# Shorter end of the edge-message GNN kernel: last two node tiles finished as one batch, spill counts read before the main loop, padding chunks skipped

A Trainium2 kernel in raw Bass, reviewed for correctness before it was run.

## The reference

~~~python
import numpy as np
import jax
import jax.numpy as jnp
def _softmax(x, axis=-1):
    return jax.nn.softmax(x, axis=axis)
def _gelu(x):
    return jax.nn.gelu(x, approximate=True)
def _silu(x):
    return jax.nn.silu(x)
def _sigmoid(x):
    return jax.nn.sigmoid(x)
def _layernorm(x, axis=-1, eps=1e-05):
    m = jnp.mean(x, axis=axis, keepdims=True)
    v = jnp.var(x, axis=axis, keepdims=True)
    return (x - m) / jnp.sqrt(v + eps)
def _scatter_add(tgt, idx, src, axis=0):
    return tgt.at[idx].add(src)
def _segment_sum(src, seg, n):
    return jax.ops.segment_sum(src, seg, n)
kernel_name = 'mk_gnn_resnorm_d1_gnn_r8_e9716a'
def setup_inputs(seed: int=0):
    np.random.seed(seed)
    _w = jnp.asarray
    def _rec_inputs():
        import jax
        import jax.numpy as jnp
        _gk = jax.random.key(seed)
        x = -0.000202 + 1 * jax.random.normal(jax.random.fold_in(_gk, 1), (6250, 128), jnp.float32)
        src = jax.random.randint(jax.random.fold_in(_gk, 2), (100000,), 0, 6250, jnp.int32)
        dst = jax.random.randint(jax.random.fold_in(_gk, 3), (100000,), 0, 6250, jnp.int32)
        _o = jnp.argsort(dst, stable=True)
        src = src[_o]
        dst = dst[_o]
        return (x, src, dst)
    x, src, dst = _rec_inputs()
    def _L0_gnn_setup():
        import jax, jax.numpy as jnp
        import numpy as np
        N_NODES = 6250
        N_EDGES = 100000
        IN_FEATS = 128
        OUT_FEATS = 128
        key = jax.random.key(seed)
        k_feat, k_src, k_dst, k_w1, k_w2, k_lw = jax.random.split(key, 6)
        feat = jax.random.normal(k_feat, (N_NODES, IN_FEATS), dtype=jnp.float32)
        src_idx = jax.random.randint(k_src, (N_EDGES,), 0, N_NODES, dtype=jnp.int64 if jax.config.jax_enable_x64 else jnp.int32)
        dst_idx = jax.random.randint(k_dst, (N_EDGES,), 0, N_NODES, dtype=jnp.int64 if jax.config.jax_enable_x64 else jnp.int32)
        w1_lim = float(np.sqrt(6.0 / (2 * IN_FEATS + IN_FEATS)))
        w2_lim = float(np.sqrt(6.0 / (IN_FEATS + OUT_FEATS)))
        lw_lim = float(np.sqrt(2.0) * np.sqrt(6.0 / (IN_FEATS + OUT_FEATS)))
        weight1 = jax.random.uniform(k_w1, (2 * IN_FEATS, IN_FEATS), jnp.float32, -w1_lim, w1_lim)
        weight2 = jax.random.uniform(k_w2, (IN_FEATS, OUT_FEATS), jnp.float32, -w2_lim, w2_lim)
        loop_weight = jax.random.uniform(k_lw, (IN_FEATS, OUT_FEATS), jnp.float32, -lw_lim, lw_lim)
        bias = jnp.zeros((OUT_FEATS,), dtype=jnp.float32)
        return {'feat': feat, 'src_idx': src_idx, 'dst_idx': dst_idx, 'weight1': weight1, 'weight2': weight2, 'loop_weight': loop_weight, 'bias': bias}
    _L0_gnn_all = _L0_gnn_setup()
    _L0_gnn_in = {k: v for k, v in _L0_gnn_all.items() if k in ('weight1', 'weight2', 'loop_weight', 'bias')}
    del _L0_gnn_all
    return {'x': x, 'src': src, 'dst': dst, 'L0_gnn_weight1': _L0_gnn_in['weight1'], 'L0_gnn_weight2': _L0_gnn_in['weight2'], 'L0_gnn_loop_weight': _L0_gnn_in['loop_weight'], 'L0_gnn_bias': _L0_gnn_in['bias']}
def reference(x, src, dst, L0_gnn_weight1, L0_gnn_weight2, L0_gnn_loop_weight, L0_gnn_bias):
    import jax
    import jax.numpy as jnp
    def _L0_gnn_ref(feat, src_idx, dst_idx, weight1, weight2, loop_weight, bias):
        import jax, jax.numpy as jnp
        import numpy as np
        N_NODES = 6250
        N_EDGES = 100000
        IN_FEATS = 128
        OUT_FEATS = 128
        feat_msg = jnp.concatenate([feat[src_idx], feat[dst_idx]], axis=-1)
        e_msg = jnp.matmul(jax.nn.relu(jnp.matmul(feat_msg, weight1)), weight2)
        rst = jax.ops.segment_sum(e_msg, dst_idx, num_segments=feat.shape[0])
        rst = rst + bias + jnp.matmul(feat, loop_weight)
        return rst
    x = _layernorm(x + _L0_gnn_ref(x, src, dst, L0_gnn_weight1, L0_gnn_weight2, L0_gnn_loop_weight, L0_gnn_bias), axis=-1)
    return x
_drawn_inputs = setup_inputs
def setup_inputs(seed=0):
    import zlib
    import numpy as np
    out = dict(_drawn_inputs(seed))
    spreads = {'L0_gnn_bias': (0.0, 0.742)}
    factors = {}
    for name, (base, spread) in spreads.items():
        noise = np.random.default_rng([zlib.crc32(name.encode()), seed]).standard_normal(out[name].shape)
        drawn = base * np.exp(spread * noise) if base else spread * noise
        out[name] = jnp.asarray(drawn.astype(out[name].dtype))
    for name, factor in factors.items():
        out[name] = (out[name] * factor).astype(out[name].dtype)
    return out
~~~

## The kernel before

This version passed the check below.

~~~python
from contextlib import ExitStack
import concourse.bass as bass
from concourse import mybir
P = 128
CH = 8
HC = CH // 2
LAG = 2
F32 = mybir.dt.float32
BF16 = mybir.dt.bfloat16
I32 = mybir.dt.int32
ALU = mybir.AluOpType
ACT = mybir.ActivationFunctionType
AX = mybir.AxisListType
EPS = 1e-5
def program(nc, x, src, dst, w1, w2, wl, bias, out, n_nodes, n_chunks):
    NG = dst.shape[1] // CH
    NI = NG // 2
    NT = out.shape[0] // P
    assert NG % 2 == 0 and NT == NI and NT > LAG and x.shape[0] >= NT * P + P and NG + 1 <= P
    with ExitStack() as ctx:
        def sb(name, shape, dt=F32):
            return ctx.enter_context(nc.sbuf_tensor(name, shape, dt))
        def bank(name):
            return ctx.enter_context(nc.psum_tensor(name, [P, HC, P], F32))
        def sem(name):
            return ctx.enter_context(nc.semaphore(name))
        src_all = sb("src_all", [P, CH * (NG + 2)], I32)
        dst_all = sb("dst_all", [P, CH * NG], I32)
        dloc = sb("dloc", [P, CH * (NG + 1)])
        src_now = sb("src_now", [P, 2, CH], I32)
        xg = sb("xg", [P, 2, CH, P])
        xgT = sb("xgT", [P, 2, HC, P])
        hot = sb("hot", [P, 2, CH, P])
        hotT = sb("hotT", [P, 2, HC, P], BF16)
        msg = sb("msg", [P, 2, HC, P])
        xwin = sb("xwin", [P, 2, P])
        xwinT = sb("xwinT", [P, P])
        bwin = sb("bwin", [P, 2, 3, P], BF16)
        brest = sb("brest", [P, P])
        xt = sb("xt", [P, P])
        xtT = sb("xtT", [P, P])
        ST = sb("ST", [P, x.shape[0]])
        ST_now = sb("ST_now", [P, P])
        base = sb("base", [P, NT, P])
        y = sb("y", [P, P])
        y_out = sb("y_out", [P, P])
        stats = sb("stats", [P, 6])
        mv = sb("mv", [P, 2])
        rstd = sb("rstd", [P, 2])
        w1s = sb("w1s", [P, 2, P])
        w2s = sb("w2s", [P, P])
        wls = sb("wls", [P, P])
        bias_row = sb("bias_row", [1, P])
        ones = sb("ones", [P, P])
        eps = sb("eps", [P, 1])
        ident = sb("ident", [P, P])
        iota = sb("iota", [P, P])
        before = sb("before", [P, P])
        lane = sb("lane", [P, 1], I32)
        ext = sb("ext", [P, 2, NG])
        col = sb("col", [P, 3])
        coli = sb("coli", [P, 3], I32)
        scaled = sb("scaled", [P, 4, NG + 1])
        START, SPILLED, SPILLED_BEFORE, LATE_BEFORE = range(4)
        table = sb("table", [1, NG + 1, 4], I32)
        pxT, phT, ppre = bank("pxT"), bank("phT"), [bank("ppre0"), bank("ppre1")]
        pS = bank("pS")
        pturn = bank("pturn")
        pprod = bank("pprod")
        piota = bank("piota")
        src_head_in, src_in, dst_in, w1_in, weights_in = (
            sem("src_head_in"), sem("src_in"), sem("dst_in"), sem("w1_in"), sem("weights_in"))
        cleared, consts_made, vec_consts_made, ST_cleared, iota_in_psum = (
            sem("cleared"), sem("consts_made"), sem("vec_consts_made"), sem("ST_cleared"), sem("iota_in_psum"))
        extremes, ext_turned, col_made, scaled_made, rows_made, table_made = (
            sem("extremes"), sem("ext_turned"), sem("col_made"), sem("scaled_made"), sem("rows_made"),
            sem("table_made"))
        src_staged, pool_turns, shifted = sem("src_staged"), sem("pool_turns"), sem("shifted")
        gathered = [[sem(f"gathered{b}{h}") for h in range(2)] for b in range(2)]
        win_in = [sem(f"win_in{b}") for b in range(2)]
        tile_in = sem("tile_in")
        x_turned, xT_copied = sem("x_turned"), sem("xT_copied")
        hot_made, hot_turned, hotT_copied = sem("hot_made"), sem("hot_turned"), sem("hotT_copied")
        turned, turn_copied = sem("turned"), sem("turn_copied")
        prod_made, prod_kept = sem("prod_made"), sem("prod_kept")
        bwin_parts, bwin_made = sem("bwin_parts"), sem("bwin_made")
        pre_made, relu_made, summed, added = sem("pre_made"), sem("relu_made"), sem("summed"), sem("added")
        ST_taken, stats_made, mv_made, root_made, rstd_made, y_normed, stored = (
            sem("ST_taken"), sem("stats_made"), sem("mv_made"), sem("root_made"), sem("rstd_made"),
            sem("y_normed"), sem("stored"))
        aggr_turns = sem("aggr_turns")
        def wait(eng, s, value):
            if not isinstance(value, int) or value > 0:
                eng.wait_ge(s, value)
        def turns(eng, step):
            for i in range(LAG + 1):
                step(i)
            with eng.Fori(LAG + 1, NI) as i:
                step(i)
        def behind(i, turn):
            return not isinstance(i, int) or i > turn
        def product(i, n):
            return (3 * i if isinstance(i, int) else 4 * i - LAG) + n
        PRODUCTS = 4 * NI - LAG
        def look_up(eng, g, what, top):
            return eng.value_load(table[0:1, bass.ds(g, 1), what:what + 1], min_val=0, max_val=top)
        def all_spilled(eng):
            return look_up(eng, NG, SPILLED_BEFORE, NG * NT)
        def spilled(eng, step):
            with eng.If(all_spilled(eng) > 0):
                with eng.Fori(0, NG) as g:
                    n = look_up(eng, g, SPILLED, NT)
                    with eng.If(n > 0):
                        t0 = look_up(eng, g, SPILLED_BEFORE, NG * NT)
                        first = look_up(eng, g, START, n_nodes)
                        with eng.Fori(0, n) as k:
                            step(t0 + k, g, nc.s_assert_within(first + P * (k + 1), P, n_nodes))
        def redone(eng, step):
            total = all_spilled(eng)
            late = look_up(eng, NG, LATE_BEFORE, NG)
            with eng.If(total + late > 0):
                with eng.Fori(0, NT) as tile:
                    step(tile, NT + tile, PRODUCTS + LAG + total + tile)
        block = ctx.enter_context(nc.Block())
        @block.sync
        def _(sp):
            head = 2 * CH
            sp.dma_start(src_all[:, 0:head], src[:, 0:head]).then_inc(src_head_in, 16)
            sp.dma_start(dst_all[:, :], dst).then_inc(dst_in, 16)
            sp.dma_start(src_all[:, head:], src[:, head:]).then_inc(src_in, 16)
            sp.wait_ge(table_made, 1)
            def load_window(b, start, turned_before):
                wait(sp, turned, turned_before)
                sp.dma_start(xwin[:, b, :], x[bass.ds(start, P), :]).then_inc(win_in[b], 16)
            def store(tile, k):
                sp.wait_ge(y_normed, k + 1)
                sp.dma_start(out[bass.ds(P * tile, P), :], y_out[:, :]).then_inc(stored, 16)
            def step(i):
                load_window(0, look_up(sp, 2 * i, START, n_nodes), 3 * (i - 1) + 1)
                if behind(i, 0):
                    wait(sp, prod_kept, product(i - 1, 1) + 1)
                sp.dma_start(xt[:, :], x[bass.ds(P * i, P), :]).then_inc(tile_in, 16)
                load_window(1, look_up(sp, 2 * i + 1, START, n_nodes), 3 * (i - 1) + 3)
                if behind(i, LAG):
                    store(i - LAG - 1, i - LAG - 1)
            turns(sp, step)
            store(NI - LAG - 1, NI - LAG - 1)
            spilled(sp, lambda t, g, start: load_window(0, start, 3 * NI + t))
            for tile in range(NT - LAG, NT):
                store(tile, tile)
            redone(sp, lambda tile, k, v: store(tile, k))
            sp.wait_ge(stored, 16 * NT)
            with sp.If(all_spilled(sp) + look_up(sp, NG, LATE_BEFORE, NG) > 0):
                sp.wait_ge(stored, 16 * 2 * NT)
        @block.gpsimd
        def _(pool):
            def gather(b, indices, x_turned_before, real=CH):
                wait(pool, x_turned, x_turned_before)
                pool.sem_inc(pool_turns, 1)
                for j in range(real):
                    count = 1 if j < real - 1 else CH - real + 1
                    pool.indirect_dma_start(
                        xg[:, b, j, :], None, x,
                        bass.IndirectOffsetOnAxis(ap=indices[:, j:j + 1], axis=0),
                    ).then_inc(gathered[b][j // HC], 16 * count)
            nc.gpsimd.memset(ident[:, :], 0.0).then_inc(cleared, 1)
            nc.gpsimd.memset(before[:, :], 1.0).then_inc(cleared, 1)
            nc.gpsimd.iota(iota[:, :], [[1, P]], base=0, channel_multiplier=0,
                           allow_small_or_imprecise_dtypes=True).then_inc(consts_made, 1)
            nc.gpsimd.iota(lane[:, :], [[0, 1]], base=0, channel_multiplier=1).then_inc(consts_made, 1)
            pool.wait_ge(cleared, 2)
            nc.gpsimd.affine_select(out=ident[:, :], in_=ident[:, :], compare_op=ALU.not_equal, fill=1.0,
                                    base=0, pattern=[[-1, P]], channel_multiplier=1).then_inc(consts_made, 1)
            nc.gpsimd.affine_select(out=before[:, :], in_=before[:, :], compare_op=ALU.is_gt, fill=0.0,
                                    base=0, pattern=[[1, P]], channel_multiplier=-1).then_inc(consts_made, 1)
            pool.wait_ge(src_head_in, 16)
            for b in range(2):
                gather(b, src_all[:, b * CH:(b + 1) * CH], 0)
            with pool.Fori(1, NI - 1) as i:
                for b in range(2):
                    pool.wait_ge(src_staged, 2 * i + b - 1)
                    gather(b, src_now[:, b, :], 2 * (2 * i + b - 1))
            for b in range(2):
                pool.wait_ge(src_staged, NG - 3 + b)
                gather(b, src_now[:, b, :], 2 * (NG - 3 + b), min(CH, n_chunks - CH * (NG - 2 + b)))
            pool.wait_ge(table_made, 1)
            def spilled_window(t, g, start):
                pool.wait_ge(src_staged, NG + t + 1)
                gather(0, src_now[:, 0, :], 2 * (NG + t))
            spilled(pool, spilled_window)
        @block.scalar
        def _(act):
            act.dma_start(w1s[:, :, :], w1.rearrange("(k p) f -> p k f", k=2)).then_inc(w1_in, 16)
            act.dma_start(wls[:, :], wl).then_inc(weights_in, 16)
            act.dma_start(bias_row[:, :], bias.rearrange("(a n) -> a n", a=1)).then_inc(weights_in, 16)
            act.dma_start(w2s[:, :], w2).then_inc(weights_in, 16)
            nc.scalar.preload_act_table(ACT.Sqrt)
            nc.scalar.memzero(ST[:, :]).then_inc(ST_cleared, 1)
            def copy_xT(u, h):
                wait(act, x_turned, u + 1)
                wait(act, pre_made, u - 1)
                nc.scalar.copy(xgT[:, h], pxT[:, :, :]).then_inc(xT_copied, 1)
            def relu(u, h):
                wait(act, pre_made, u + 1)
                wait(act, summed, u - 1)
                nc.scalar.activation(msg[:, h], ppre[h][:, :, :], ACT.Relu).then_inc(relu_made, 1)
            def copy_turned(v, to, products_before):
                wait(act, turned, v + 1)
                wait(act, prod_made, products_before)
                nc.scalar.copy(to[:, :], pturn[:, 0, :]).then_inc(turn_copied, 1)
            def root(k):
                wait(act, mv_made, k + 1)
                wait(act, y_normed, k)
                nc.scalar.activation(rstd[:, 0:1], mv[:, 1:2], ACT.Sqrt, bias=eps[:, 0:1]).then_inc(root_made, 1)
            def step(i):
                for b in range(2):
                    for h in range(2):
                        u = 4 * i + 2 * b + h
                        copy_xT(u, h)
                        if (b, h) == (0, 0):
                            copy_turned(3 * i, xwinT, product(i - 1, 2) + 1 if behind(i, 0) else 0)
                        elif (b, h) == (0, 1):
                            copy_turned(3 * i + 1, xtT, product(i - 1, 1) + 1 if behind(i, 0) else 0)
                        elif (b, h) == (1, 0):
                            copy_turned(3 * i + 2, xwinT, product(i, 0) + 1)
                        if behind(u, 0):
                            relu(u - 1, (h + 1) % 2)
                        if (b, h) == (0, 0) and behind(i, LAG):
                            root(i - LAG - 1)
            act.wait_ge(vec_consts_made, 2)
            turns(act, step)
            relu(2 * NG - 1, 1)
            root(NI - LAG - 1)
            def spilled_window(t, g, start):
                u = 2 * (NG + t)
                copy_xT(u, 0)
                copy_turned(3 * NI + t, xwinT, PRODUCTS + t)
                relu(u, 0)
                copy_xT(u + 1, 1)
                relu(u + 1, 1)
            act.wait_ge(table_made, 1)
            spilled(act, spilled_window)
            for tile in range(NT - LAG, NT):
                root(tile)
            redone(act, lambda tile, k, v: root(k))
        @block.tensor
        def _(pe):
            def turn_x(u, b, h, fills):
                pe.wait_ge(gathered[b][h], 16 * HC * fills)
                wait(pe, xT_copied, u)
                for j in range(HC):
                    last = nc.tensor.transpose(pxT[:, j, :], xg[:, b, h * HC + j, :], ident[:, :])
                last.then_inc(x_turned, 1)
            def turn_hot(u, b, h, made):
                wait(pe, hot_made, made)
                wait(pe, hotT_copied, u)
                for j in range(HC):
                    last = nc.tensor.transpose(phT[:, j, :], hot[:, b, h * HC + j, :], ident[:, :])
                last.then_inc(hot_turned, 1)
            def turn_small(v, tile, arrived, fills):
                wait(pe, arrived, 16 * fills)
                wait(pe, turn_copied, v)
                nc.tensor.transpose(pturn[:, 0, :], tile, ident[:, :]).then_inc(turned, 1)
            def window_product(n_turned, v):
                wait(pe, turn_copied, n_turned)
                wait(pe, prod_kept, v)
                nc.tensor.matmul(pprod[:, 0, :], xwinT[:, :], w1s[:, 1, :], start=True, stop=True).then_inc(prod_made, 1)
            def tile_product(n_turned, v):
                wait(pe, turn_copied, n_turned)
                wait(pe, prod_kept, v)
                nc.tensor.matmul(pprod[:, 0, :], xtT[:, :], wls[:, :], start=True, stop=False)
                nc.tensor.matmul(pprod[:, 0, :], ones[0:1, :], bias_row[:, :], start=False, stop=True
                                 ).then_inc(prod_made, 1)
            def sum_product(k, v):
                wait(pe, ST_taken, k + 1)
                wait(pe, prod_kept, v)
                nc.tensor.matmul(pprod[:, 0, :], ST_now[:, :], w2s[:, :], start=True, stop=True).then_inc(prod_made, 1)
            def pre(u, b, h, windows):
                wait(pe, xT_copied, u + 1)
                wait(pe, hotT_copied, u + 1)
                wait(pe, relu_made, u - 1)
                if h == 0:
                    wait(pe, bwin_made, windows)
                for j in range(HC):
                    nc.tensor.matmul(ppre[h][:, j, :], xgT[:, h, j, :], w1s[:, 0, :], start=True, stop=False)
                    for part in range(3):
                        last = nc.tensor.matmul(ppre[h][:, j, :], hotT[:, h, j, :], bwin[:, b, part, :],
                                                start=False, stop=(part == 2))
                last.then_inc(pre_made, 1)
            def sums(u, groups_before, b, h):
                wait(pe, relu_made, u + 1)
                if h == 0:
                    wait(pe, added, groups_before)
                for j in range(HC):
                    last = nc.tensor.matmul(pS[:, 0, :], msg[:, h, j, :], hot[:, b, h * HC + j, :],
                                            start=(h == 0 and j == 0), stop=(h == 1 and j == HC - 1))
                last.then_inc(summed, 1)
            pe.wait_ge(consts_made, 4)
            pe.wait_ge(dst_in, 16)
            pe.wait_ge(extremes, 2)
            for k in range(2):
                last = nc.tensor.transpose(phT[0:NG, k, :], ext[:, k, :], ident[:, :])
            last.then_inc(ext_turned, 1)
            turn_x(0, 0, 0, 1)
            pe.wait_ge(scaled_made, 4)
            for k in range(4):
                last = nc.tensor.matmul(ppre[0][:, k, 0:NG + 1], ones[0:NG, :], scaled[0:NG, k, :],
                                        start=True, stop=True)
            last.then_inc(rows_made, 1)
            pe.wait_ge(w1_in, 16)
            pe.wait_ge(weights_in, 48)
            def step(i):
                for b in range(2):
                    g = 2 * i + b
                    for h in range(2):
                        u = 2 * g + h
                        if behind(u, 0):
                            turn_x(u, b, h, i + 1)
                        turn_hot(u, b, h, u + 1)
                        if h == 0:
                            turn_small(3 * i + 2 * b, xwin[:, b, :], win_in[b], i + 1)
                        elif b == 0:
                            turn_small(3 * i + 1, xt[:, :], tile_in, i + 1)
                        if h == 0:
                            if behind(u, 0):
                                pre(u - 1, 1 - b, 1, None)
                            window_product(3 * i + 2 * b + 1, product(i, 2 * b))
                            if behind(u, 1):
                                sums(u - 2, g - 1, 1 - b, 0)
                        else:
                            pre(u - 1, b, 0, g + 1)
                            if b == 0:
                                tile_product(3 * i + 2, product(i, 1))
                            elif behind(i, LAG - 1):
                                sum_product(i - LAG, product(i, 3))
                            if behind(u, 1):
                                sums(u - 2, g - 1, 1 - b, 1)
            turns(pe, step)
            pre(2 * NG - 1, 1, 1, None)
            sums(2 * NG - 2, NG - 1, 1, 0)
            sums(2 * NG - 1, NG - 1, 1, 1)
            def spilled_window(t, g, start):
                u = 2 * (NG + t)
                turn_x(u, 0, 0, NI + t + 1)
                turn_hot(u, 0, 0, u + 2)
                turn_small(3 * NI + t, xwin[:, 0, :], win_in[0], NI + t + 1)
                window_product(3 * NI + t + 1, PRODUCTS + t)
                pre(u, 0, 0, NG + t + 1)
                turn_x(u + 1, 0, 1, NI + t + 1)
                turn_hot(u + 1, 0, 1, u + 3)
                pre(u + 1, 0, 1, None)
                sums(u, NG + t, 0, 0)
                sums(u + 1, NG + t, 0, 1)
            pe.wait_ge(table_made, 1)
            spilled(pe, spilled_window)
            total = all_spilled(pe)
            for n in range(LAG):
                sum_product(NT - LAG + n, PRODUCTS + n + total)
            redone(pe, lambda tile, k, v: sum_product(k, v))
        @block.vector
        def _(dve):
            nc.vector.memset(ones[:, :], 1.0).then_inc(vec_consts_made, 1)
            nc.vector.memset(eps[:, :], EPS).then_inc(vec_consts_made, 1)
            nc.vector.memset(dloc[:, CH * NG:], -1.0).then_inc(vec_consts_made, 1)
            dve.wait_ge(consts_made, 4)
            nc.vector.tensor_copy(piota[:, 0, :], iota[:, :]).then_inc(iota_in_psum, 1)
            nc.vector.tensor_scalar(coli[:, 2:3], lane[:, :], 1, 7, ALU.arith_shift_right, ALU.logical_shift_left
                                    ).then_inc(col_made, 1)
            dve.wait_ge(dst_in, 16)
            grouped = dst_all[:, :].rearrange("p (g j) -> p g j", j=CH)
            for k, op in enumerate((ALU.min, ALU.max)):
                nc.vector.tensor_reduce(ext[:, k, :], grouped, AX.X, op).then_inc(extremes, 1)
            dve.wait_ge(ext_turned, 1)
            for k, op in enumerate((ALU.min, ALU.max)):
                nc.vector.tensor_reduce(col[0:NG, k:k + 1], phT[0:NG, k, :], AX.X, op).then_inc(col_made, 1)
            dve.wait_ge(col_made, 3)
            least, greatest, late = (col[0:NG, k:k + 1] for k in range(3))
            nc.vector.tensor_tensor(coli[0:NG, 0:1], greatest, least, ALU.subtract).then_inc(col_made, 1)
            nc.vector.scalar_tensor_tensor(late, coli[0:NG, 2:3], float(-P * (LAG - 1)), least, ALU.add, ALU.is_gt
                                           ).then_inc(col_made, 1)
            dve.wait_ge(col_made, 5)
            nc.vector.tensor_scalar(coli[0:NG, 1:2], coli[0:NG, 0:1], 7, None, ALU.arith_shift_right
                                    ).then_inc(col_made, 1)
            dve.wait_ge(col_made, 6)
            windows = coli[0:NG, 1:2]
            for k, (weight, value) in enumerate(((ident, least), (ident, windows), (before, windows), (before, late))):
                nc.vector.tensor_scalar(scaled[0:NG, k, :], weight[0:NG, 0:NG + 1], value, None, ALU.mult
                                        ).then_inc(scaled_made, 1)
            dve.wait_ge(rows_made, 1)
            nc.vector.tensor_copy(table[0:1, :, :], ppre[0][0:1, :, 0:NG + 1].rearrange("p k g -> p g k")
                                  ).then_inc(table_made, 1)
            nc.vector.tensor_tensor(dloc[:, 0:CH * NG].rearrange("p (g j) -> p g j", j=CH), grouped,
                                    ppre[0][:, START, 0:NG].unsqueeze(2).to_broadcast([P, NG, CH]), ALU.subtract
                                    ).then_inc(table_made, 1)
            dve.wait_ge(table_made, 2)
            dve.wait_ge(iota_in_psum, 1)
            dve.wait_ge(vec_consts_made, 3)
            def make_hot(g, b, h, halves_before):
                wait(dve, summed, halves_before)
                d = dloc[:, bass.ds(CH * g + h * HC, HC)]
                nc.vector.tensor_tensor(hot[:, b, h * HC:(h + 1) * HC, :],
                                        piota[:, 0:1, :].to_broadcast([P, HC, P]),
                                        d.unsqueeze(2).to_broadcast([P, HC, P]), ALU.is_equal).then_inc(hot_made, 1)
            def copy_hotT(u, h):
                wait(dve, hot_turned, u + 1)
                wait(dve, pre_made, u - 1)
                nc.vector.tensor_copy(hotT[:, h], phT[:, :, :]).then_inc(hotT_copied, 1)
            def keep_window(b, g, v, halves_before):
                wait(dve, prod_made, v + 1)
                wait(dve, pre_made, halves_before)
                parts = [bwin[:, b, n, :] for n in range(3)]
                nc.vector.tensor_copy(parts[0], pprod[:, 0, :]).then_inc(bwin_parts, 1)
                dve.wait_ge(bwin_parts, 3 * g + 1)
                nc.vector.tensor_tensor(brest[:, :], pprod[:, 0, :], parts[0], ALU.subtract).then_inc(prod_kept, 1)
                dve.wait_ge(prod_kept, v + 1)
                nc.vector.tensor_copy(parts[1], brest[:, :]).then_inc(bwin_parts, 1)
                dve.wait_ge(bwin_parts, 3 * g + 2)
                nc.vector.tensor_tensor(parts[2], brest[:, :], parts[1], ALU.subtract).then_inc(bwin_parts, 1)
                dve.wait_ge(bwin_parts, 3 * g + 3)
                dve.sem_inc(bwin_made, 1)
            def add_sums(g, start):
                wait(dve, summed, 2 * g + 2)
                wait(dve, added, g)
                part = ST[:, bass.ds(start, P)]
                nc.vector.tensor_tensor(part, pS[:, 0, :], part, ALU.add).then_inc(added, 1)
            def take_sums(tile, k, groups, v):
                wait(dve, added, groups)
                wait(dve, prod_made, v)
                nc.vector.tensor_copy(ST_now[:, :], ST[:, bass.ds(P * tile, P)]).then_inc(ST_taken, 1)
            def keep_tile(tile, k, v):
                wait(dve, prod_made, v + 1)
                nc.vector.tensor_tensor(y[:, :].unsqueeze(1), pprod[:, 0:1, :], base[:, bass.ds(tile, 1), :], ALU.add
                                        ).then_inc(prod_kept, 1)
                dve.wait_ge(prod_kept, v + 1)
                nc.vector.bn_stats(stats[:, :], y[:, :]).then_inc(stats_made, 1)
                dve.wait_ge(stats_made, k + 1)
                dve.sem_inc(aggr_turns, 1)
                nc.vector.bn_aggr(mv[:, :], stats[:, :]).then_inc(mv_made, 1)
            def normalise(k):
                dve.wait_ge(root_made, k + 1)
                nc.vector.reciprocal(rstd[:, 1:2], rstd[:, 0:1]).then_inc(rstd_made, 1)
                dve.wait_ge(rstd_made, k + 1)
                wait(dve, stored, 16 * k)
                nc.vector.tensor_scalar(y_out[:, :], y[:, :], mv[:, 0:1], rstd[:, 1:2], ALU.subtract, ALU.mult
                                        ).then_inc(y_normed, 1)
            def step(i):
                for b in range(2):
                    g = 2 * i + b
                    for h in range(2):
                        u = 2 * g + h
                        copy_hotT(u, h)
                        make_hot(g + h, (b + h) % 2, 1 - h, u - 2)
                        if h == 0:
                            if behind(i, 0):
                                add_sums(g - 2, look_up(dve, g - 2, START, n_nodes))
                            keep_window(b, g, product(i, 2 * b), 2 * (g - 1))
                            if b == 1 and behind(i, LAG - 1):
                                take_sums(i - LAG, i - LAG, 2 * i, product(i, 0))
                        else:
                            wait(dve, x_turned, u + 1)
                            nc.vector.tensor_copy(src_now[:, b, :], src_all[:, bass.ds(CH * (g + 2), CH)]
                                                  ).then_inc(src_staged, 1)
                            if b == 0:
                                wait(dve, prod_made, product(i, 1) + 1)
                                nc.vector.tensor_tensor(base[:, bass.ds(i, 1), :], pprod[:, 0:1, :],
                                                        xt[:, :].unsqueeze(1), ALU.add).then_inc(prod_kept, 1)
                                if behind(i, LAG):
                                    normalise(i - LAG - 1)
                            elif behind(i, LAG - 1):
                                keep_tile(i - LAG, i - LAG, product(i, 3))
            make_hot(0, 0, 0, 0)
            dve.wait_ge(src_in, 16)
            dve.wait_ge(ST_cleared, 1)
            turns(dve, step)
            normalise(NI - LAG - 1)
            for g in range(NG - 2, NG):
                add_sums(g, look_up(dve, g, START, n_nodes))
            def spilled_window(t, g, start):
                u = 2 * (NG + t)
                nc.vector.tensor_copy(src_now[:, 0, :], src_all[:, bass.ds(CH * g, CH)]).then_inc(src_staged, 1)
                d = dloc[:, bass.ds(CH * g, CH)]
                nc.vector.tensor_scalar(d, d, float(-P), None, ALU.add).then_inc(shifted, 1)
                dve.wait_ge(shifted, t + 1)
                make_hot(g, 0, 0, u)
                make_hot(g, 0, 1, u)
                copy_hotT(u, 0)
                keep_window(0, NG + t, PRODUCTS + t, u)
                copy_hotT(u + 1, 1)
                add_sums(NG + t, start)
            spilled(dve, spilled_window)
            total = all_spilled(dve)
            for n in range(LAG):
                tile = NT - LAG + n
                take_sums(tile, tile, NG + total, PRODUCTS + n + total)
                keep_tile(tile, tile, PRODUCTS + n + total)
                normalise(tile)
            def once_more(tile, k, v):
                take_sums(tile, k, NG + total, v)
                keep_tile(tile, k, v)
                normalise(k)
            redone(dve, once_more)
def kernel(x, src, dst, L0_gnn_weight1, L0_gnn_weight2, L0_gnn_loop_weight, L0_gnn_bias):
    import numpy as np
    import concourse.bacc as bacc
    from concourse.bass_utils import run_bass_kernel_spmd as run
    x, src, dst = np.asarray(x), np.asarray(src), np.asarray(dst)
    n_nodes, n_edges = x.shape[0], src.shape[0]
    tiles = -(-n_nodes // P)
    groups = 2 * tiles
    chunks = -(-n_edges // P)
    assert (groups - 1) * CH + HC < chunks <= groups * CH
    def edge_table(a, fill, n):
        a = np.concatenate([a, np.full(n * CH * P - a.shape[0], fill, a.dtype)])
        return np.ascontiguousarray(a.reshape(n * CH, P).T)
    arrays = {
        "x": np.concatenate([x, np.zeros(((tiles + 1) * P - n_nodes, x.shape[1]), x.dtype)]),
        "src": edge_table(src, 0, groups + 2),
        "dst": edge_table(dst, n_nodes, groups),
        "w1": np.asarray(L0_gnn_weight1), "w2": np.asarray(L0_gnn_weight2),
        "wl": np.asarray(L0_gnn_loop_weight), "bias": np.asarray(L0_gnn_bias),
    }
    nc = bacc.Bacc("TRN2", target_bir_lowering=False, num_devices=1)
    aps = [nc.dram_tensor(name, a.shape, mybir.dt.from_np(a.dtype), kind="ExternalInput").ap()
           for name, a in arrays.items()]
    out = nc.dram_tensor("out", (tiles * P, x.shape[1]), F32, kind="ExternalOutput").ap()
    program(nc, *aps, out, n_nodes, chunks)
    r = run(nc, [arrays], core_ids=[0])
    return r.results[0]["out"][:n_nodes]
~~~

## The change

The change shortens the tail after the main loop. The last `LAG` node tiles, formerly finished one after another through sum, product, statistics, root, normalisation and store, now go through each stage together in buffers with a `LAG` axis. The counts of spilled windows and late groups are loaded once on each engine that calls `turns`, before the dynamic loop, and kept in registers. The padding chunks of the last half-group are left out of its matmuls, and a few tail steps on ScalarE and VectorE are reordered so that other engines are released sooner.

~~~diff
--- before.py
+++ after.py
@@ -39,15 +39,16 @@
         brest = sb("brest", [P, P])
         xt = sb("xt", [P, P])
         xtT = sb("xtT", [P, P])
         ST = sb("ST", [P, x.shape[0]])
-        ST_now = sb("ST_now", [P, P])
+        ST_now = sb("ST_now", [P, LAG, P])
         base = sb("base", [P, NT, P])
-        y = sb("y", [P, P])
-        y_out = sb("y_out", [P, P])
-        stats = sb("stats", [P, 6])
-        mv = sb("mv", [P, 2])
-        rstd = sb("rstd", [P, 2])
+        y = sb("y", [P, LAG, P])
+        y_out = sb("y_out", [P, LAG, P])
+        stats = sb("stats", [P, LAG, 6])
+        mv = sb("mv", [P, LAG, 2])
+        std = sb("std", [P, LAG])
+        rstd = sb("rstd", [P, LAG])
         w1s = sb("w1s", [P, 2, P])
         w2s = sb("w2s", [P, P])
         wls = sb("wls", [P, P])
         bias_row = sb("bias_row", [1, P])
@@ -94,34 +95,35 @@
                 eng.wait_ge(s, value)
         def turns(eng, step):
             for i in range(LAG + 1):
                 step(i)
+            eng.wait_ge(table_made, 1)
+            windows = look_up(eng, NG, SPILLED_BEFORE, NG * NT)
+            late = look_up(eng, NG, LATE_BEFORE, NG)
             with eng.Fori(LAG + 1, NI) as i:
                 step(i)
+            return windows, late
         def behind(i, turn):
             return not isinstance(i, int) or i > turn
         def product(i, n):
             return (3 * i if isinstance(i, int) else 4 * i - LAG) + n
         PRODUCTS = 4 * NI - LAG
         def look_up(eng, g, what, top):
             return eng.value_load(table[0:1, bass.ds(g, 1), what:what + 1], min_val=0, max_val=top)
-        def all_spilled(eng):
-            return look_up(eng, NG, SPILLED_BEFORE, NG * NT)
-        def spilled(eng, step):
-            with eng.If(all_spilled(eng) > 0):
+        def spilled(eng, windows, step):
+            with eng.If(windows > 0):
                 with eng.Fori(0, NG) as g:
                     n = look_up(eng, g, SPILLED, NT)
                     with eng.If(n > 0):
                         t0 = look_up(eng, g, SPILLED_BEFORE, NG * NT)
                         first = look_up(eng, g, START, n_nodes)
                         with eng.Fori(0, n) as k:
                             step(t0 + k, g, nc.s_assert_within(first + P * (k + 1), P, n_nodes))
-        def redone(eng, step):
-            total = all_spilled(eng)
-            late = look_up(eng, NG, LATE_BEFORE, NG)
-            with eng.If(total + late > 0):
+        NORMS = NT - LAG + 1
+        def redone(eng, windows, late, step):
+            with eng.If(windows + late > 0):
                 with eng.Fori(0, NT) as tile:
-                    step(tile, NT + tile, PRODUCTS + LAG + total + tile)
+                    step(tile, NORMS + tile, PRODUCTS + 1 + windows + tile)
         block = ctx.enter_context(nc.Block())
         @block.sync
         def _(sp):
             head = 2 * CH
@@ -131,28 +133,28 @@
             sp.wait_ge(table_made, 1)
             def load_window(b, start, turned_before):
                 wait(sp, turned, turned_before)
                 sp.dma_start(xwin[:, b, :], x[bass.ds(start, P), :]).then_inc(win_in[b], 16)
-            def store(tile, k):
+            def store(tile, k, n=1):
                 sp.wait_ge(y_normed, k + 1)
-                sp.dma_start(out[bass.ds(P * tile, P), :], y_out[:, :]).then_inc(stored, 16)
+                sp.dma_start(out[bass.ds(P * tile, P * n), :].rearrange("(t p) f -> p t f", p=P), y_out[:, 0:n, :]
+                             ).then_inc(stored, 16)
             def step(i):
                 load_window(0, look_up(sp, 2 * i, START, n_nodes), 3 * (i - 1) + 1)
                 if behind(i, 0):
                     wait(sp, prod_kept, product(i - 1, 1) + 1)
                 sp.dma_start(xt[:, :], x[bass.ds(P * i, P), :]).then_inc(tile_in, 16)
                 load_window(1, look_up(sp, 2 * i + 1, START, n_nodes), 3 * (i - 1) + 3)
                 if behind(i, LAG):
                     store(i - LAG - 1, i - LAG - 1)
-            turns(sp, step)
+            windows, late = turns(sp, step)
             store(NI - LAG - 1, NI - LAG - 1)
-            spilled(sp, lambda t, g, start: load_window(0, start, 3 * NI + t))
-            for tile in range(NT - LAG, NT):
-                store(tile, tile)
-            redone(sp, lambda tile, k, v: store(tile, k))
-            sp.wait_ge(stored, 16 * NT)
-            with sp.If(all_spilled(sp) + look_up(sp, NG, LATE_BEFORE, NG) > 0):
-                sp.wait_ge(stored, 16 * 2 * NT)
+            spilled(sp, windows, lambda t, g, start: load_window(0, start, 3 * NI + t))
+            store(NT - LAG, NORMS - 1, LAG)
+            redone(sp, windows, late, lambda tile, k, v: store(tile, k))
+            sp.wait_ge(stored, 16 * NORMS)
+            with sp.If(windows + late > 0):
+                sp.wait_ge(stored, 16 * (NORMS + NT))
         @block.gpsimd
         def _(pool):
             def gather(b, indices, x_turned_before, real=CH):
                 wait(pool, x_turned, x_turned_before)
@@ -183,12 +185,13 @@
             for b in range(2):
                 pool.wait_ge(src_staged, NG - 3 + b)
                 gather(b, src_now[:, b, :], 2 * (NG - 3 + b), min(CH, n_chunks - CH * (NG - 2 + b)))
             pool.wait_ge(table_made, 1)
+            windows = look_up(pool, NG, SPILLED_BEFORE, NG * NT)
             def spilled_window(t, g, start):
                 pool.wait_ge(src_staged, NG + t + 1)
                 gather(0, src_now[:, 0, :], 2 * (NG + t))
-            spilled(pool, spilled_window)
+            spilled(pool, windows, spilled_window)
         @block.scalar
         def _(act):
             act.dma_start(w1s[:, :, :], w1.rearrange("(k p) f -> p k f", k=2)).then_inc(w1_in, 16)
             act.dma_start(wls[:, :], wl).then_inc(weights_in, 16)
@@ -207,12 +210,12 @@
             def copy_turned(v, to, products_before):
                 wait(act, turned, v + 1)
                 wait(act, prod_made, products_before)
                 nc.scalar.copy(to[:, :], pturn[:, 0, :]).then_inc(turn_copied, 1)
-            def root(k):
+            def root(k, n=1):
                 wait(act, mv_made, k + 1)
                 wait(act, y_normed, k)
-                nc.scalar.activation(rstd[:, 0:1], mv[:, 1:2], ACT.Sqrt, bias=eps[:, 0:1]).then_inc(root_made, 1)
+                nc.scalar.activation(std[:, 0:n], mv[:, 0:n, 1], ACT.Sqrt, bias=eps[:, 0:1]).then_inc(root_made, 1)
             def step(i):
                 for b in range(2):
                     for h in range(2):
                         u = 4 * i + 2 * b + h
@@ -227,23 +230,21 @@
                             relu(u - 1, (h + 1) % 2)
                         if (b, h) == (0, 0) and behind(i, LAG):
                             root(i - LAG - 1)
             act.wait_ge(vec_consts_made, 2)
-            turns(act, step)
+            windows, late = turns(act, step)
+            root(NI - LAG - 1)
             relu(2 * NG - 1, 1)
-            root(NI - LAG - 1)
             def spilled_window(t, g, start):
                 u = 2 * (NG + t)
                 copy_xT(u, 0)
                 copy_turned(3 * NI + t, xwinT, PRODUCTS + t)
                 relu(u, 0)
                 copy_xT(u + 1, 1)
                 relu(u + 1, 1)
-            act.wait_ge(table_made, 1)
-            spilled(act, spilled_window)
-            for tile in range(NT - LAG, NT):
-                root(tile)
-            redone(act, lambda tile, k, v: root(k))
+            spilled(act, windows, spilled_window)
+            root(NORMS - 1, LAG)
+            redone(act, windows, late, lambda tile, k, v: root(k))
         @block.tensor
         def _(pe):
             def turn_x(u, b, h, fills):
                 pe.wait_ge(gathered[b][h], 16 * HC * fills)
@@ -270,31 +271,33 @@
                 wait(pe, prod_kept, v)
                 nc.tensor.matmul(pprod[:, 0, :], xtT[:, :], wls[:, :], start=True, stop=False)
                 nc.tensor.matmul(pprod[:, 0, :], ones[0:1, :], bias_row[:, :], start=False, stop=True
                                  ).then_inc(prod_made, 1)
-            def sum_product(k, v):
+            def sum_product(k, v, n=1):
                 wait(pe, ST_taken, k + 1)
                 wait(pe, prod_kept, v)
-                nc.tensor.matmul(pprod[:, 0, :], ST_now[:, :], w2s[:, :], start=True, stop=True).then_inc(prod_made, 1)
-            def pre(u, b, h, windows):
+                for t in range(n):
+                    last = nc.tensor.matmul(pprod[:, t, :], ST_now[:, t, :], w2s[:, :], start=True, stop=True)
+                last.then_inc(prod_made, 1)
+            def pre(u, b, h, bwins, chunks=HC):
                 wait(pe, xT_copied, u + 1)
                 wait(pe, hotT_copied, u + 1)
                 wait(pe, relu_made, u - 1)
                 if h == 0:
-                    wait(pe, bwin_made, windows)
-                for j in range(HC):
+                    wait(pe, bwin_made, bwins)
+                for j in range(chunks):
                     nc.tensor.matmul(ppre[h][:, j, :], xgT[:, h, j, :], w1s[:, 0, :], start=True, stop=False)
                     for part in range(3):
                         last = nc.tensor.matmul(ppre[h][:, j, :], hotT[:, h, j, :], bwin[:, b, part, :],
                                                 start=False, stop=(part == 2))
                 last.then_inc(pre_made, 1)
-            def sums(u, groups_before, b, h):
+            def sums(u, groups_before, b, h, chunks=HC):
                 wait(pe, relu_made, u + 1)
                 if h == 0:
                     wait(pe, added, groups_before)
-                for j in range(HC):
+                for j in range(chunks):
                     last = nc.tensor.matmul(pS[:, 0, :], msg[:, h, j, :], hot[:, b, h * HC + j, :],
-                                            start=(h == 0 and j == 0), stop=(h == 1 and j == HC - 1))
+                                            start=(h == 0 and j == 0), stop=(h == 1 and j == chunks - 1))
                 last.then_inc(summed, 1)
             pe.wait_ge(consts_made, 4)
             pe.wait_ge(dst_in, 16)
             pe.wait_ge(extremes, 2)
@@ -334,12 +337,13 @@
                             elif behind(i, LAG - 1):
                                 sum_product(i - LAG, product(i, 3))
                             if behind(u, 1):
                                 sums(u - 2, g - 1, 1 - b, 1)
-            turns(pe, step)
-            pre(2 * NG - 1, 1, 1, None)
+            windows, late = turns(pe, step)
+            chunks = n_chunks - 2 * HC * NG + HC
+            pre(2 * NG - 1, 1, 1, None, chunks)
             sums(2 * NG - 2, NG - 1, 1, 0)
-            sums(2 * NG - 1, NG - 1, 1, 1)
+            sums(2 * NG - 1, NG - 1, 1, 1, chunks)
             def spilled_window(t, g, start):
                 u = 2 * (NG + t)
                 turn_x(u, 0, 0, NI + t + 1)
                 turn_hot(u, 0, 0, u + 2)
@@ -350,14 +354,11 @@
                 turn_hot(u + 1, 0, 1, u + 3)
                 pre(u + 1, 0, 1, None)
                 sums(u, NG + t, 0, 0)
                 sums(u + 1, NG + t, 0, 1)
-            pe.wait_ge(table_made, 1)
-            spilled(pe, spilled_window)
-            total = all_spilled(pe)
-            for n in range(LAG):
-                sum_product(NT - LAG + n, PRODUCTS + n + total)
-            redone(pe, lambda tile, k, v: sum_product(k, v))
+            spilled(pe, windows, spilled_window)
+            sum_product(NORMS - 1, PRODUCTS + windows, LAG)
+            redone(pe, windows, late, lambda tile, k, v: sum_product(k, v))
         @block.vector
         def _(dve):
             nc.vector.memset(ones[:, :], 1.0).then_inc(vec_consts_made, 1)
             nc.vector.memset(eps[:, :], EPS).then_inc(vec_consts_made, 1)
@@ -422,28 +423,35 @@
                 wait(dve, summed, 2 * g + 2)
                 wait(dve, added, g)
                 part = ST[:, bass.ds(start, P)]
                 nc.vector.tensor_tensor(part, pS[:, 0, :], part, ALU.add).then_inc(added, 1)
-            def take_sums(tile, k, groups, v):
+            def take_sums(tile, k, groups, v, n=1):
                 wait(dve, added, groups)
                 wait(dve, prod_made, v)
-                nc.vector.tensor_copy(ST_now[:, :], ST[:, bass.ds(P * tile, P)]).then_inc(ST_taken, 1)
-            def keep_tile(tile, k, v):
+                nc.vector.tensor_copy(ST_now[:, 0:n, :].rearrange("f t n -> f (t n)"),
+                                      ST[:, bass.ds(P * tile, P * n)]).then_inc(ST_taken, 1)
+            def keep_tile(tile, k, v, n=1):
                 wait(dve, prod_made, v + 1)
-                nc.vector.tensor_tensor(y[:, :].unsqueeze(1), pprod[:, 0:1, :], base[:, bass.ds(tile, 1), :], ALU.add
+                nc.vector.tensor_tensor(y[:, 0:n, :], pprod[:, 0:n, :], base[:, bass.ds(tile, n), :], ALU.add
                                         ).then_inc(prod_kept, 1)
                 dve.wait_ge(prod_kept, v + 1)
-                nc.vector.bn_stats(stats[:, :], y[:, :]).then_inc(stats_made, 1)
+                for t in range(n):
+                    last = nc.vector.bn_stats(stats[:, t, :], y[:, t, :])
+                last.then_inc(stats_made, 1)
                 dve.wait_ge(stats_made, k + 1)
                 dve.sem_inc(aggr_turns, 1)
-                nc.vector.bn_aggr(mv[:, :], stats[:, :]).then_inc(mv_made, 1)
-            def normalise(k):
+                for t in range(n):
+                    last = nc.vector.bn_aggr(mv[:, t, :], stats[:, t, :])
+                last.then_inc(mv_made, 1)
+            def normalise(k, n=1):
                 dve.wait_ge(root_made, k + 1)
-                nc.vector.reciprocal(rstd[:, 1:2], rstd[:, 0:1]).then_inc(rstd_made, 1)
+                nc.vector.reciprocal(rstd[:, 0:n], std[:, 0:n]).then_inc(rstd_made, 1)
                 dve.wait_ge(rstd_made, k + 1)
                 wait(dve, stored, 16 * k)
-                nc.vector.tensor_scalar(y_out[:, :], y[:, :], mv[:, 0:1], rstd[:, 1:2], ALU.subtract, ALU.mult
-                                        ).then_inc(y_normed, 1)
+                for t in range(n):
+                    last = nc.vector.tensor_scalar(y_out[:, t, :], y[:, t, :], mv[:, t, 0:1], rstd[:, t:t + 1],
+                                                   ALU.subtract, ALU.mult)
+                last.then_inc(y_normed, 1)
             def step(i):
                 for b in range(2):
                     g = 2 * i + b
                     for h in range(2):
@@ -470,12 +478,12 @@
                                 keep_tile(i - LAG, i - LAG, product(i, 3))
             make_hot(0, 0, 0, 0)
             dve.wait_ge(src_in, 16)
             dve.wait_ge(ST_cleared, 1)
-            turns(dve, step)
+            windows, late = turns(dve, step)
+            add_sums(NG - 2, look_up(dve, NG - 2, START, n_nodes))
             normalise(NI - LAG - 1)
-            for g in range(NG - 2, NG):
-                add_sums(g, look_up(dve, g, START, n_nodes))
+            add_sums(NG - 1, look_up(dve, NG - 1, START, n_nodes))
             def spilled_window(t, g, start):
                 u = 2 * (NG + t)
                 nc.vector.tensor_copy(src_now[:, 0, :], src_all[:, bass.ds(CH * g, CH)]).then_inc(src_staged, 1)
                 d = dloc[:, bass.ds(CH * g, CH)]
@@ -486,20 +494,17 @@
                 copy_hotT(u, 0)
                 keep_window(0, NG + t, PRODUCTS + t, u)
                 copy_hotT(u + 1, 1)
                 add_sums(NG + t, start)
-            spilled(dve, spilled_window)
-            total = all_spilled(dve)
-            for n in range(LAG):
-                tile = NT - LAG + n
-                take_sums(tile, tile, NG + total, PRODUCTS + n + total)
-                keep_tile(tile, tile, PRODUCTS + n + total)
-                normalise(tile)
+            spilled(dve, windows, spilled_window)
+            take_sums(NT - LAG, NORMS - 1, NG + windows, PRODUCTS + windows, LAG)
+            keep_tile(NT - LAG, NORMS - 1, PRODUCTS + windows, LAG)
+            normalise(NORMS - 1, LAG)
             def once_more(tile, k, v):
-                take_sums(tile, k, NG + total, v)
+                take_sums(tile, k, NG + windows, v)
                 keep_tile(tile, k, v)
                 normalise(k)
-            redone(dve, once_more)
+            redone(dve, windows, late, once_more)
 def kernel(x, src, dst, L0_gnn_weight1, L0_gnn_weight2, L0_gnn_loop_weight, L0_gnn_bias):
     import numpy as np
     import concourse.bacc as bacc
     from concourse.bass_utils import run_bass_kernel_spmd as run
~~~

## The check

The check is the build for the chip, then a run in the instruction-level simulator with its race detector on. The run must end, and the outputs must be finite and agree with the reference within bounds. The ways it can end:

A. it passes
B. a data race: two accesses to the same memory (SBUF, PSUM or DRAM) that nothing orders, a PSUM bank conflict among them
C. a semaphore race: a wait that different increments can meet, or an increment or clear that is not ordered with a wait and can change what the wait sees
D. deadlock or hang: instructions wait on each other for ever, whether the build finds the cycle, the simulator stops, or the run times out
E. NaN or inf turns up in an output or on the way
F. wrong values: finite, but they differ from the reference by more than the check allows
G. a read of memory that was never written or still holds another tile's data, or an access out of bounds
H. the build refuses the kernel: no space, an operand or instruction that the hardware rules do not allow, or a check of the builder such as low-precision accumulation
I. the chip stops the program with an error

## The review, before the run

Sizes: 6250 nodes give NT = NI = 49 and NG = 98. 100000 edges give 782 chunks. PRODUCTS = 4·49 − 2 = 194 and NORMS = 48.

**Counts.**
- The loop takes sums for k = 0..46. The batch uses k = NORMS − 1 = 47, and the redo starts at 48.
- `ST_taken`, `stats_made`, `mv_made`, `root_made`, `rstd_made` and `y_normed` each rise once for the batch, because where a step has two instructions only `last` increments. Their waits ask for 48.
- `prod_made` and `prod_kept` stand at 194 + windows before the batch and rise by one. The redo's `PRODUCTS + 1 + windows + tile` matches.
- There are 47 single stores and one double store, so `16 * NORMS` is exact. Each store is ordered by `y_normed`, and the next y_out write waits for `stored`, so one is in flight at a time.

**Buffer reuse.**
- `ST_now`: the batch write waits for `prod_made` 194, which includes the PE's read for tile 46.
- `pprod[:, 0:2]`: the PE waits for `prod_kept` 194. Both matmuls start in one bank. The second start clears bits but not data, as the Trainium skill's PSUM page states, and neither accumulates further. The kernel already packs four such products in `ppre`.
- `std` and `rstd`: `root(k)` waits for `y_normed` k, so the earlier reciprocal and normalisation are over.
- `y` and `mv`: tile 46's reads precede `take_sums` in DVE order. `keep_tile` then waits on a PE product that waited for `ST_taken`.

**Increment on the last only.** The first `bn_stats`, `bn_aggr` and `tensor_scalar` of the batch carry no increment. The first `bn_aggr` reads what the first `bn_stats` wrote, after a wait on the second's completion. This holds if VectorE completes in order; the skill calls its queue strict FIFO. The PE code already uses this form, but it is new on VectorE here.

**Reordered tail.**
- `root(46)` now precedes `relu(195)`. It needs `mv_made` 47, hence `sum_product(46)`, which runs inside the last turn and needs only `relu(192)` and earlier. There is no cycle.
- `add_sums(96)` needs `summed` 194, from `sums(193)` in the last turn. It releases `sums(194)`, which waits for `added` 97. `normalise(46)` needs `root(46)`, already reachable.
- `relu(195)` needs `pre(195)` and `summed` 194. Both are available.

**Skipped chunks.** `chunks = 782 − 784 + 4 = 2`, matching real chunks 780 and 781. `relu(195)` still reads four chunks of `ppre[1]`; the last two hold finite results of `pre(193)`. `msg` gets them, but `sums` reads two. The stop flag falls on `j == chunks - 1`, so the `pS` group closes. The spill path keeps full chunks.

**Registers and table.** `turns` waits for `table_made` 1 before the loads. VectorE makes the table before its own turns, without ScalarE, so the early wait cannot lock. `windows` and `late` live across the main loop. Earlier code already carried `total` into nested `If` and `Fori`, so only the longer lifetime is new. On VectorE the names first hold APs and are rebound after their last use; in `pre` the parameter became `bwins`.

**Shapes.** `out[bass.ds(P * tile, P * n), :].rearrange(...)` gives [128, n, 128], equal to `y_out[:, 0:n, :]`. The batch covers rows 6016 to 6271 of 6272. `base[:, ds(47, 2)]` fits 49. `mv[:, 0:n, 1]` is [128, n] with a step of two, matching `std[:, 0:n]`. Rearranging an AP with a register offset is new, but `dloc` already takes `unsqueeze` and broadcast after a dynamic slice. Second slots are written before they are read.

**Numerics.** Arithmetic per tile is unchanged; dropped chunks held only padding.

The least trusted place is the pair of unsignalled VectorE instructions in the batch, followed by the rearranged dynamic store.

A 85%, B 5%, C 1%, D 2%, E 1%, F 1%, G 1%, H 3%, I 1%.

Forecast: A

## The result

The version passed the check.

## Why

The check passed, so on the path this input took the simulator and its race detector found no fault and the outputs agreed within the bounds. The code shows why the riskiest places hold.

**One increment for two instructions.** The batch raises each tail compute semaphore once, by `last.then_inc(...)` where a step has two instructions. The in-loop tiles raise `ST_taken`, `mv_made` and `y_normed` to 47, and `NORMS - 1 = 47` makes the batch wait for 48. VectorE runs in order, so completion of the second `bn_stats` covers the first, and the detector accepted that. Had both batch matmuls incremented `prod_made`, `keep_tile` would have met its wait after the first one, with the second still writing the `pprod` bank.

**Store counts.** There are 47 single stores and one double store: 48 · 16 = 768, which is `sp.wait_ge(stored, 16 * NORMS)`. Leaving the old `16 * NT` (784) would have made SP wait for an increment that nothing sends when no redo happens. A new store follows `y_normed`, whose writer waited for all earlier stores, so increments of two stores never mix.

**Separate root and reciprocal buffers.** The old `rstd` held the root in column 0 and its reciprocal in column 1. Two roots side by side need both columns, so `std` and `rstd` are now separate. In the old layout the second tile's root would have landed in the reciprocal's column.

**Two products in one bank.** Both matmuls use `start=True` in the `pprod` bank. The second clears written-bits, not data, and nothing accumulates on the first product afterwards. If the first product had taken an accumulating matmul after the second's start, its partial sum would have been overwritten.

**Reordered tail.** In code order ScalarE has `root(46)` then `relu(195)`, and VectorE has `add_sums(96)`, `normalise(46)`, `add_sums(97)`. `root(46)` needs `mv_made` 47, which `keep_tile(46)` gives inside the last turn. `add_sums(96)` needs `summed` 194 from `sums(193)`, also in the last turn. `sums(194)` then gets its `added` 97, `normalise(46)` gets its root, and `relu(195)` lets `sums(195)` release `add_sums(97)`. Had `normalise(46)` stood after `add_sums(97)`, this would still finish, but `root(46)` placed behind a wait that depends on `normalise(46)` would not.

**Skipped chunks.** `chunks = 782 − 784 + 4 = 2`. The assertion in `kernel` keeps the value between 1 and 4. `relu(195)` reads four slices of `ppre[1]`; the unwritten two keep finite results of `pre(193)`, and `sums` reads only two slices of `msg`. A count of 1 would have dropped a chunk of real edges. The dropped chunks are padding with destination 6250, a row cut off by `[:n_nodes]`.

**Early table loads.** `turns` waits for `table_made` 1 before its two `look_up` calls. The first increment is the table write itself, and VectorE makes it before its own turns.

**Not settled.** A group of 1024 sorted edges spans about 64 nodes against a window of 128, and `late` needs a lag beyond 128 nodes. Drawn uniformly, these destinations should give `windows` and `late` of zero. The bodies of `spilled`, and of `redone` with its new `NORMS` offsets, are checked by count only (not run, as far as anything above shows). No timing is shown, so the gain is not settled either.

## On a chip

No chip run is shown. The batch relies on a wait on the second VectorE instruction's semaphore also covering the first one's writes; the Trainium skill's PSUM page calls the VectorE queue strict FIFO, and its VectorE page reports measured stale same-engine reads that a semaphore or one intervening operation removed, which supports this form without naming it. The two-product `pprod` bank rests on the PSUM page's measured rule that a starting matmul clears bits and not data.

## The review in hindsight

The forecast was right. What decided it was putting numbers on the tail semaphores: loop indices 0 to 46, index 47 for the batch, 48 for the redo, and `16 * NORMS` for the stores. The trace of the reordered tail mattered as much, because it placed `root(46)`, `relu(195)`, `add_sums(96)` and `normalise(46)` against what the last turn already supplies, instead of assuming that a reorder is harmless.

The least trusted place, the unsignalled VectorE instructions, was the right one to single out, since the form was new on that engine. It was left as resting on in-order completion, and the run confirmed that for the simulator.

One gap is real. The review checked the counts of the spill and redo paths but did not ask whether this input enters them. The group span of about 64 nodes against a window of 128 would have shown that a pass says little about those branches.

## What to carry to other kernels

When several steps are merged into one batch with a single increment, recount every semaphore from the first trip to the final wait, including offsets used by later optional paths. Check that the increment sits on the last instruction, that the engine's instructions complete in order (DMAs on one queue need not), and that each buffer has a slot per batched item. When tail work is reordered across engines, list for each wait which earlier instruction supplies it. Ask also which branches the test input takes, since a run exercises only those.
